# A change to a kernel

A Trainium2 kernel in Tile. Each change is traced through the code before it is run; then its result is given, and at the end why.

## The inputs

The reference program's inputs, by name, type and shape:

~~~text
x: float32 [3327, 1024]
adj: float32 [3327, 3327]
L0_gnn_adj_scaling_factor: float32 []
L0_gnn_weight: float32 [1024, 1024]
L0_gnn_wgt_alpha: float32 []
L0_gnn_act_alpha: float32 []
L0_gnn_act_alpha2: float32 []
L1_gnn_W: float32 [8, 1024, 64]
L1_gnn_a1: float32 [8, 64]
L1_gnn_a2: float32 [8, 64]
L1_gnn_W1: float32 [256, 512]
L1_gnn_b1: float32 [256]
L1_gnn_W2: float32 [256, 256]
L1_gnn_b2: float32 [256]
L1_gnn_W3: float32 [512, 256]
L1_gnn_b3: float32 [512]
L1_gnn_W4: float32 [1024, 512]
L1_gnn_b4: float32 [1024]
~~~

## The kernel

This version passes the check below.

~~~python
from contextlib import ExitStack
import concourse.bass as bass
import concourse.tile as tile
from concourse import mybir
from concourse._compat import with_exitstack
from concourse.masks import make_identity
F32 = mybir.dt.float32
BF16 = mybir.dt.bfloat16
F32R = mybir.dt.float32r
U8 = mybir.dt.uint8
AF = mybir.ActivationFunctionType
ALU = mybir.AluOpType
AX = mybir.AxisListType
PSUM = bass.MemoryType.PSUM
DRAM = bass.MemoryType.DRAM
P = 128
N = 3327
T = (N + P - 1) // P
NP = T * P
TH = T // 2
F = 1024
KF = F // P
FC = F // 512
NH = 8
HD = 64
EMB = NH * HD
HC = HD + 1
HW = 4 * HC
NPAIR = NH // 2
D1, D2, D3 = 256, 256, 512
EPS = 1e-5
SLOPE = 0.2
ROUND = 12582912.0
QA = 15.0
QW = 7.0
SUBS = [range(0, 7), range(7, 13), range(13, 20), range(20, 26)]
def rows_of(t):
    return min(P, N - t * P)
@with_exitstack
def two_layer_kernel(
    ctx: ExitStack,
    tc: tile.TileContext,
    x: bass.AP,
    adj: bass.AP,
    adj_t: bass.AP,
    asf: bass.AP,
    w0: bass.AP,
    wgt_alpha: bass.AP,
    act_alpha: bass.AP,
    act_alpha2: bass.AP,
    w_heads: bass.AP,
    a1: bass.AP,
    a2: bass.AP,
    w1t: bass.AP,
    b1: bass.AP,
    w2t: bass.AP,
    b2: bass.AP,
    w3t: bass.AP,
    b3: bass.AP,
    w4t: bass.AP,
    b4: bass.AP,
    out: bass.AP,
):
    nc = tc.nc
    const = ctx.enter_context(tc.tile_pool(name="const", bufs=1))
    dram = ctx.enter_context(tc.tile_pool(name="dram", bufs=1, space=DRAM))
    small = ctx.enter_context(tc.tile_pool(name="small", bufs=4))
    ident = const.tile([P, P], F32, name="ident")
    make_identity(nc, ident)
    ident_b = const.tile([P, P], BF16, name="ident_b")
    nc.vector.tensor_copy(ident_b, ident)
    ones = const.tile([P, P], F32, name="ones")
    nc.gpsimd.memset(ones, 1.0)
    x1_d = dram.tile([N, F], F32, name="x1_d")
    mask_d = dram.tile([T, P, T, P], U8, name="mask_d")
    feat_d = dram.tile([NH, T, P, HW], F32, name="feat_d")
    dsum_d = dram.tile([NPAIR, T, P, HW], F32, name="dsum_d")
    src_d = dram.tile([NH, NP], F32, name="src_d")
    enc_d = dram.tile([N, EMB], F32, name="enc_d")
    ndst = const.tile([P, T, NH], F32, name="ndst")
    ratio = const.tile([P, T, NH], F32, name="ratio")
    def scalar(ap, name):
        t = const.tile([P, 1], F32, name=name)
        nc.sync.dma_start(t, ap.rearrange("(o d) -> o d", o=1).to_broadcast([P, 1]))
        return t
    def reciprocal(t, name):
        r = const.tile([P, 1], F32, name=name)
        nc.vector.reciprocal(r, t)
        return r
    def scaled(t, c, name):
        r = const.tile([P, 1], F32, name=name)
        nc.vector.tensor_scalar(r, t, c, None, ALU.mult)
        return r
    asf_t = scalar(asf, "asf_t")
    wa_t = scalar(wgt_alpha, "wa_t")
    aa_t = scalar(act_alpha, "aa_t")
    aa2_t = scalar(act_alpha2, "aa2_t")
    r_asf = reciprocal(asf_t, "r_asf")
    r_wa = reciprocal(wa_t, "r_wa")
    r_aa = reciprocal(aa_t, "r_aa")
    r_aa2 = reciprocal(aa2_t, "r_aa2")
    act_delta = scaled(aa_t, 1.0 / QA, "act_delta")
    wgt_delta = scaled(wa_t, 1.0 / QW, "wgt_delta")
    sup_delta = scaled(aa2_t, 1.0 / QA, "sup_delta")
    def inverse_std(var, n, eps, tag):
        v = small.tile([P, 1], F32, tag=f"{tag}v", name=f"{tag}v")
        nc.vector.tensor_scalar(v[:n], var, eps, None, ALU.add)
        s = small.tile([P, 1], F32, tag=f"{tag}s", name=f"{tag}s")
        nc.scalar.activation(s[:n], v[:n], AF.Sqrt)
        r = small.tile([P, 1], F32, tag=f"{tag}r", name=f"{tag}r")
        nc.vector.reciprocal(r[:n], s[:n])
        q = small.tile([P, 1], F32, tag=f"{tag}q", name=f"{tag}q")
        nc.vector.scalar_tensor_tensor(q[:n], v[:n], r[:n], s[:n], ALU.mult, ALU.add)
        nc.vector.tensor_scalar(q[:n], q[:n], 0.5, None, ALU.mult)
        nc.vector.reciprocal(r[:n], q[:n])
        return r
    def normalised(dst, src, n):
        stats = small.tile([P, FC, 6], F32, tag="stats", name="stats")
        for c in range(FC):
            nc.vector.bn_stats(stats[:n, c, :], src[:n, c * 512 : (c + 1) * 512])
        mv = small.tile([P, 2], F32, tag="mv", name="mv")
        nc.vector.bn_aggr(mv[:n], stats[:n].rearrange("p c s -> p (c s)"))
        r = inverse_std(mv[:n, 1:2], n, EPS, "ln")
        nc.vector.tensor_scalar(dst[:n], src[:n], mv[:n, 0:1], r[:n], ALU.subtract, ALU.mult)
    with tc.tile_pool(name="supp", bufs=1) as supp:
        s_int = supp.tile([P, T, F], F32, name="s_int")
        with tc.tile_pool(name="wq", bufs=1) as wqp, tc.tile_pool(
            name="s1", bufs=2
        ) as s1, tc.tile_pool(name="s1_tp", bufs=2, space=PSUM) as tp_ps, tc.tile_pool(
            name="s1_mm", bufs=2, space=PSUM
        ) as mm_ps:
            w = wqp.tile([P, KF, F], F32, name="w")
            for k in range(KF):
                nc.sync.dma_start(w[:, k, :], w0[k * P : (k + 1) * P, :])
            w_int = wqp.tile([P, KF, F], BF16, name="w_int")
            def total(parts, tag):
                col = small.tile([P, 1], F32, tag=f"{tag}c", name=f"{tag}c")
                nc.vector.tensor_reduce(col, parts, AX.X, ALU.add)
                ps = mm_ps.tile([P, F], F32, tag="mm", name=f"{tag}p")
                nc.tensor.matmul(ps[:, 0:1], ones, col, start=True, stop=True)
                return ps[:, 0:1]
            sums = small.tile([P, KF], F32, name="sums")
            nc.vector.tensor_reduce(sums, w, AX.X, ALU.add)
            mean = small.tile([P, 1], F32, name="mean")
            nc.vector.tensor_scalar(mean, total(sums, "wm"), 1.0 / (F * F), None, ALU.mult)
            squares = small.tile([P, KF], F32, name="squares")
            for k in range(KF):
                nc.vector.tensor_scalar(w[:, k, :], w[:, k, :], mean, None, ALU.subtract)
                sq = s1.tile([P, F], F32, tag="ws", name="sq")
                nc.scalar.activation(sq, w[:, k, :], AF.Square, accum_out=squares[:, k : k + 1])
            var = small.tile([P, 1], F32, name="var")
            nc.vector.tensor_scalar(var, total(squares, "wv"), 1.0 / (F * F - 1), None, ALU.mult)
            r_std = inverse_std(var, P, 0.0, "w")
            for k in range(KF):
                wk = w[:, k, :]
                nc.vector.tensor_scalar(wk, wk, r_std, r_wa, ALU.mult, ALU.mult)
                nc.vector.tensor_scalar(wk, wk, 1.0, -1.0, ALU.min, ALU.max)
                nc.vector.tensor_scalar(wk, wk, QW, ROUND, ALU.mult, ALU.add)
                nc.scalar.activation(w_int[:, k, :], wk, AF.Copy, bias=-ROUND)
            for t in range(T):
                n = rows_of(t)
                xt = s1.tile([P, F], F32, name="xt", bufs=3)
                nc.sync.dma_start(xt[:n], x[t * P : t * P + n, :])
                normalised(xt, xt, n)
                nc.vector.tensor_scalar(xt[:n], xt[:n], 0.0, r_aa[:n], ALU.max, ALU.mult)
                nc.vector.tensor_scalar(xt[:n], xt[:n], 1.0, QA, ALU.min, ALU.mult)
                xq = s1.tile([P, F], BF16, name="xq")
                nc.vector.tensor_scalar(xq[:n], xt[:n], ROUND, -ROUND, ALU.add, ALU.add)
                tp = tp_ps.tile([P, KF, P], BF16, name="tp")
                for k in range(KF):
                    nc.tensor.transpose(tp[:, k, :n], xq[:n, k * P : (k + 1) * P], ident_b[:n, :n])
                xqt = s1.tile([P, KF, P], BF16, name="xqt")
                nc.scalar.copy(xqt[:, :, :n], tp[:, :, :n])
                mm = mm_ps.tile([P, F], F32, tag="mm", name="mm")
                for c in range(FC):
                    for k in range(KF):
                        nc.tensor.matmul(
                            mm[:n, c * 512 : (c + 1) * 512],
                            xqt[:, k, :n],
                            w_int[:, k, c * 512 : (c + 1) * 512],
                            start=(k == 0),
                            stop=(k == KF - 1),
                        )
                st = s_int[:n, t, :]
                nc.scalar.activation(st, mm[:n], AF.Copy, scale=act_delta[:n])
                nc.vector.tensor_scalar(st, st, wgt_delta[:n], 0.0, ALU.mult, ALU.max)
                nc.vector.tensor_scalar(st, st, r_aa2[:n], 1.0, ALU.mult, ALU.min)
                nc.vector.tensor_scalar(st, st, QA, ROUND, ALU.mult, ALU.add)
                nc.scalar.activation(st, st, AF.Copy, bias=-ROUND)
        with tc.tile_pool(name="wh", bufs=1) as whp, tc.tile_pool(
            name="at", bufs=2
        ) as atp, tc.tile_pool(name="s2", bufs=2) as s2, tc.tile_pool(
            name="s2_mm", bufs=2, space=PSUM
        ) as mm_ps, tc.tile_pool(name="s2_tp", bufs=2, space=PSUM) as tp_ps, tc.tile_pool(
            name="s2_wh", bufs=2, space=PSUM
        ) as wh_ps:
            whead = whp.tile([P, KF, EMB], F32, name="whead")
            nc.sync.dma_start(whead, w_heads.rearrange("(k p) e -> p k e", p=P))
            a1_t = whp.tile([P, EMB], F32, name="a1_t")
            nc.sync.dma_start(a1_t, a1.partition_broadcast(P))
            a2_t = whp.tile([P, EMB], F32, name="a2_t")
            nc.sync.dma_start(a2_t, a2.partition_broadcast(P))
            def heads(t, h):
                n = rows_of(t)
                ht = s2.tile([P, KF, P], F32, name="ht", bufs=1)
                for g in range(KF // 4):
                    tp = tp_ps.tile([P, 4, P], F32, tag="tp2", name="tp2")
                    for q in range(4):
                        k = 4 * g + q
                        nc.tensor.transpose(tp[:, q, :n], h[:n, k * P : (k + 1) * P], ident[:n, :n])
                    nc.scalar.activation(ht[:, 4 * g : 4 * g + 4, :n], tp[:, :, :n], AF.Relu)
                whm = wh_ps.tile([P, EMB], F32, name="whm")
                for k in range(KF):
                    nc.tensor.matmul(
                        whm[:n], ht[:, k, :n], whead[:, k, :], start=(k == 0), stop=(k == KF - 1)
                    )
                wht = s2.tile([P, EMB], F32, name="wht")
                nc.scalar.copy(wht[:n], whm[:n])
                src = small.tile([P, NH], F32, name="src")
                if n < P:
                    nc.vector.memset(src, 0.0)
                dst = small.tile([P, NH], F32, name="dst")
                for a_t, e in ((a1_t, src), (a2_t, dst)):
                    prod = s2.tile([P, EMB], F32, name="prod", bufs=1)
                    nc.vector.tensor_tensor(prod[:n], wht[:n], a_t[:n], ALU.mult)
                    nc.vector.tensor_reduce(
                        e[:n], prod[:n].rearrange("p (h d) -> p h d", d=HD), AX.X, ALU.add
                    )
                nc.vector.tensor_scalar(ndst[:n, t], dst[:n], -1.0, None, ALU.mult)
                nc.scalar.activation(ratio[:, t], src, AF.Exp, scale=1.0 - SLOPE)
                sp = tp_ps.tile([P, 4, P], F32, tag="tp2", name="sp")
                nc.tensor.transpose(sp[:NH, 0, :], src, ident)
                srct = s2.tile([NH, P], F32, name="srct")
                nc.scalar.copy(srct, sp[:NH, 0, :])
                nc.gpsimd.dma_start(src_d[:, t * P : (t + 1) * P], srct)
                ft = s2.tile([P, NH, 2, HC], F32, name="ft", bufs=1)
                wh3 = wht.rearrange("p (h d) -> p h d", d=HD)
                for q, slope in enumerate((1.0, SLOPE)):
                    nc.scalar.activation(ft[:n, :, q, HD], dst[:n], AF.Exp, scale=slope)
                    nc.vector.tensor_tensor(
                        ft[:n, :, q, :HD],
                        wh3[:n],
                        ft[:n, :, q, HD:].to_broadcast([n, NH, HD]),
                        ALU.mult,
                    )
                fw = s2.tile([P, NH, 2, 2 * HC], F32R, name="fw", bufs=1)
                f2 = ft.rearrange("p h q c -> p h (q c)")
                nc.scalar.copy(fw[:n, :, 0], f2[:n])
                nc.vector.tensor_tensor(fw[:n, :, 1], f2[:n], fw[:n, :, 0].bitcast(F32), ALU.subtract)
                dw = s2.tile([P, NPAIR, 2, 2, HC], F32R, name="dw", bufs=1)
                for q in range(2):
                    nc.scalar.copy(
                        dw[:n, :, q],
                        fw[:n, :, q, HC:].bitcast(F32).rearrange("p (g e) c -> p g e c", e=2),
                    )
                nc.gpsimd.dma_start(
                    feat_d[:, t, :n].rearrange("h p c -> p h c"), fw[:n].rearrange("p h q c -> p h (q c)")
                )
                nc.gpsimd.dma_start(
                    dsum_d[:, t, :n].rearrange("g p c -> p g c"),
                    dw[:n].bitcast(F32).rearrange("p g q e c -> p g (q e c)"),
                )
            before = None
            for t in range(T):
                n = rows_of(t)
                at = atp.tile([P, T, P], F32, name="at")
                nc.sync.dma_start(at, adj_t[t])
                mk = s2.tile([P, T, P], U8, name="mk")
                nc.gpsimd.tensor_scalar(mk, at, 0.0, None, ALU.is_gt)
                if n < P:
                    nc.gpsimd.memset(mk[:, :, n:], 1)
                nc.gpsimd.dma_start(mask_d[t], mk)
                xt = s2.tile([P, F], F32, name="xt2")
                nc.sync.dma_start(xt[:n], x[t * P : t * P + n, :])
                mm = mm_ps.tile([P, F], F32, name="mm2")
                for j in range(T):
                    m = rows_of(j)
                    for c in range(FC):
                        nc.tensor.matmul(
                            mm[:n, c * 512 : (c + 1) * 512],
                            at[:m, j, :n],
                            s_int[:m, j, c * 512 : (c + 1) * 512],
                            start=(j == 0),
                            stop=(j == T - 1),
                        )
                y = s2.tile([P, F], F32, name="y")
                nc.scalar.activation(y[:n], mm[:n], AF.Copy, scale=r_asf[:n])
                nc.vector.tensor_scalar(y[:n], y[:n], asf_t[:n], sup_delta[:n], ALU.mult, ALU.mult)
                nc.vector.tensor_tensor(xt[:n], xt[:n], y[:n], ALU.add)
                nc.gpsimd.dma_start(x1_d[t * P : t * P + n, :], xt[:n])
                normalised(y, xt, n)
                if before is not None:
                    heads(*before)
                before = (t, y)
            heads(*before)
    with tc.tile_pool(name="mask", bufs=1) as maskp, tc.tile_pool(
        name="fw", bufs=3
    ) as fwp, tc.tile_pool(name="mf", bufs=2) as mfp, tc.tile_pool(name="md", bufs=2) as mdp, tc.tile_pool(
        name="sel", bufs=4
    ) as selp, tc.tile_pool(name="s3", bufs=1) as s3, tc.tile_pool(
        name="s3_acc", bufs=7, space=PSUM
    ) as acc_ps, tc.tile_pool(name="s3_m", bufs=1, space=PSUM) as m_ps:
        def features(ap):
            f = fwp.tile([P, T, HW], F32R, tag="f", name="f")
            last = rows_of(T - 1)
            nc.sync.dma_start(f[:, : T - 1].bitcast(F32), ap[: T - 1].rearrange("t p c -> p t c"))
            nc.sync.dma_start(f[:last, T - 1].bitcast(F32), ap[T - 1, :last])
            return f
        def all_edges(g, blocks, masks):
            dw = features(dsum_d[g])
            parts = mdp.tile([P, len(blocks), 2, 2 * HC], F32, tag="parts", name="parts", bufs=1)
            md = mdp.tile([P, len(blocks), 2 * HC], F32, tag="md", name="md")
            state = {}
            def step(i, j):
                if j % TH == 0:
                    state["mf"] = mfp.tile([P, TH, P], F32R, tag="mf", name="mf")
                    nc.scalar.copy(state["mf"], masks[i][:, j : j + TH, :])
                if j == 0:
                    state["ps"] = m_ps.tile([P, 2, 2 * HC], F32, tag="mps", name="mps")
                m = rows_of(j)
                nc.tensor.matmul(
                    state["ps"].rearrange("p q c -> p (q c)"),
                    state["mf"][:m, j % TH, :],
                    dw[:m, j, :],
                    start=(j == 0),
                    stop=(j == T - 1),
                )
                if j == T - 1:
                    nc.scalar.copy(parts[:, i], state["ps"])
                    if i == len(blocks) - 1:
                        nc.vector.tensor_tensor(md, parts[:, :, 0], parts[:, :, 1], ALU.add)
            steps = [(lambda i=i, j=j: step(i, j)) for i in range(len(blocks)) for j in range(T)]
            return md, steps
        def attend(h, f, sub, mask, md):
            nb = len(sub)
            lo_i = sub[0] * P
            srow = s3.tile([P, 7, P], F32, tag="srow", name="srow", bufs=2)
            nc.sync.dma_start(
                srow[:, :nb].rearrange("p b i -> p (b i)"),
                src_d[h, lo_i : lo_i + nb * P].partition_broadcast(P),
            )
            accs = [acc_ps.tile([P, HW], F32, tag="acc", name="acc") for _ in sub]
            for j in range(T):
                m = rows_of(j)
                sel = selp.tile([P, 7, P], F32R, tag="sel", name="sel")
                nc.vector.scalar_tensor_tensor(
                    sel[:m, :nb],
                    srow[:m, :nb],
                    ndst[:m, j, h : h + 1],
                    mask[:m, :, j, :],
                    ALU.is_gt,
                    ALU.mult,
                )
                for b in range(nb):
                    nc.tensor.matmul(
                        accs[b], sel[:m, b, :], f[:m, j, :], start=(j == 0), stop=(j == T - 1)
                    )
                yield
            xs = s3.tile([P, 7, 2, 2 * HC], F32, tag="xs", name="xs")
            for b in range(nb):
                nc.scalar.copy(xs[:, b], accs[b].rearrange("p (q c) -> p q c", q=2))
            su = s3.tile([P, 7, 2, HC], F32, tag="su", name="su", bufs=2)
            s2d = su.rearrange("p b q c -> p b (q c)")
            nc.vector.tensor_tensor(s2d[:, :nb], xs[:, :nb, 0], xs[:, :nb, 1], ALU.add)
            up, dn = su[:, :nb, 0], su[:, :nb, 1]
            rt = ratio[:, sub[0] : sub[0] + nb, h : h + 1]
            nc.vector.tensor_tensor(up, up, rt.to_broadcast([P, nb, HC]), ALU.mult)
            nc.vector.tensor_tensor(dn, md, dn, ALU.subtract)
            nc.vector.tensor_tensor(up, up, dn, ALU.add)
            rs = small.tile([P, 7, 1], F32, tag="rs", name="rs")
            nc.vector.reciprocal(rs[:, :nb], up[:, :, HD:])
            ht = s3.tile([P, 7, HD], F32, tag="ht3", name="ht3", bufs=2)
            nc.vector.tensor_tensor(
                ht[:, :nb], up[:, :, :HD], rs[:, :nb].to_broadcast([P, nb, HD]), ALU.mult
            )
            ex = s3.tile([P, 7, HD], F32, tag="ex", name="ex")
            nc.vector.tensor_scalar(ex[:, :nb], ht[:, :nb], 0.0, None, ALU.min)
            nc.scalar.activation(ex[:, :nb], ex[:, :nb], AF.Exp)
            nc.vector.scalar_tensor_tensor(ht[:, :nb], ex[:, :nb], -1.0, ht[:, :nb], ALU.add, ALU.max)
            full = nb if sub[-1] < T - 1 else nb - 1
            cols = slice(h * HD, (h + 1) * HD)
            nc.gpsimd.dma_start(
                enc_d[lo_i : lo_i + full * P, cols].rearrange("(b p) d -> p b d", p=P), ht[:, :full]
            )
            if full < nb:
                n = rows_of(T - 1)
                nc.gpsimd.dma_start(enc_d[lo_i + full * P :, cols], ht[:n, full])
        for c in range(2):
            subs = SUBS[2 * c : 2 * c + 2]
            blocks = [t for sub in subs for t in sub]
            first = blocks[0]
            masks = []
            for sub in subs:
                mask = maskp.tile([P, len(sub), T, P], U8, tag=f"mask{len(sub)}", name="mask")
                for b, t in enumerate(sub):
                    nc.sync.dma_start(mask[:, b], mask_d[t])
                masks.append(mask)
            by_block = [mask[:, b] for mask, sub in zip(masks, subs) for b in range(len(sub))]
            md, steps = all_edges(0, blocks, by_block)
            for step in steps:
                step()
            for g in range(NPAIR):
                after = all_edges(g + 1, blocks, by_block) if g + 1 < NPAIR else (None, [])
                pending = list(after[1])
                n_steps, done, taken = 2 * 2 * T, 0, 0
                for e in range(2):
                    h = 2 * g + e
                    f = features(feat_d[h])
                    for sub, mask in zip(subs, masks):
                        r = slice(sub[0] - first, sub[0] - first + len(sub))
                        for _ in attend(h, f, sub, mask, md[:, r, e * HC : (e + 1) * HC]):
                            done += 1
                            upto = len(pending) * done // n_steps
                            for step in pending[taken:upto]:
                                step()
                            taken = upto
                md = after[0]
    with tc.tile_pool(name="mw", bufs=1) as mw, tc.tile_pool(name="s4", bufs=2) as s4, tc.tile_pool(
        name="s4_ps", bufs=4, space=PSUM
    ) as ps_p, tc.tile_pool(name="s4_o", bufs=2, space=PSUM) as o_ps:
        def weight(ap, k, m, name):
            wt = mw.tile([P, k, m], F32, name=name)
            nc.sync.dma_start(wt, ap.rearrange("(k p) m -> p k m", p=P))
            return wt
        def bias(ap, m, name):
            bt = mw.tile([P, m], F32, name=name)
            with nc.allow_non_contiguous_dma(reason="a bias of a few hundred elements"):
                nc.sync.dma_start(bt, ap.rearrange("(m p) -> p m", p=P))
            return bt
        w1, bb1 = weight(w1t, EMB // P, D1, "w1"), bias(b1, D1 // P, "bb1")
        w2, bb2 = weight(w2t, D1 // P, D2, "w2"), bias(b2, D2 // P, "bb2")
        w3, bb3 = weight(w3t, D2 // P, D3, "w3"), bias(b3, D3 // P, "bb3")
        w4 = weight(w4t, D3 // P, F, "w4")
        bb4 = mw.tile([P, F], F32, name="bb4")
        nc.sync.dma_start(bb4, b4.partition_broadcast(P))
        def dense(xt, k_n, wt, bt, m_n, cols, tag):
            yt = s4.tile([P, m_n, 512], F32, tag=tag, name=tag)
            for m in range(m_n):
                ps = ps_p.tile([P, 512], F32, tag="ps", name=f"{tag}_ps")
                for k in range(k_n):
                    nc.tensor.matmul(
                        ps[:, :cols],
                        wt[:, k, m * P : (m + 1) * P],
                        xt[:, k, :cols],
                        start=(k == 0),
                        stop=(k == k_n - 1),
                    )
                nc.scalar.activation(
                    yt[:, m, :cols], ps[:, :cols], AF.Relu, bias=bt[:, m : m + 1]
                )
            return yt
        for t0 in range(0, T, 4):
            tiles = range(t0, min(t0 + 4, T))
            cols = sum(rows_of(t) for t in tiles)
            enc = s4.tile([P, 4, EMB], F32, name="enc")
            x1 = s4.tile([P, 4, F], F32, name="x1")
            for q, t in enumerate(tiles):
                n = rows_of(t)
                nc.sync.dma_start(enc[:n, q, :], enc_d[t * P : t * P + n, :])
                nc.sync.dma_start(x1[:n, q, :], x1_d[t * P : t * P + n, :])
            enct = s4.tile([P, EMB // P, 512], F32, name="enct")
            for k in range(EMB // P):
                tp = ps_p.tile([P, 512], F32, tag="ps", name="tp4")
                for q, t in enumerate(tiles):
                    n = rows_of(t)
                    nc.tensor.transpose(
                        tp[:, q * P : q * P + n], enc[:n, q, k * P : (k + 1) * P], ident[:n, :n]
                    )
                nc.vector.tensor_copy(enct[:, k, :cols], tp[:, :cols])
            h1 = dense(enct, EMB // P, w1, bb1, D1 // P, cols, "h1")
            h2 = dense(h1, D1 // P, w2, bb2, D2 // P, cols, "h2")
            h3 = dense(h2, D2 // P, w3, bb3, D3 // P, cols, "h3")
            for q, t in enumerate(tiles):
                n = rows_of(t)
                ps = o_ps.tile([P, F], F32, name="o")
                for c in range(FC):
                    for k in range(D3 // P):
                        nc.tensor.matmul(
                            ps[:n, c * 512 : (c + 1) * 512],
                            h3[:, k, q * P : q * P + n],
                            w4[:, k, c * 512 : (c + 1) * 512],
                            start=(k == 0),
                            stop=(k == D3 // P - 1),
                        )
                yo = s4.tile([P, F], F32, name="yo")
                nc.vector.tensor_tensor(yo[:n], ps[:n], bb4[:n], ALU.add)
                nc.vector.tensor_tensor(yo[:n], yo[:n], x1[:n, q, :], ALU.add)
                nc.gpsimd.dma_start(out[t * P : t * P + n, :], yo[:n])
def kernel(**inputs):
    import numpy as np
    import concourse.bacc as bacc
    from concourse.bass_utils import run_bass_kernel_spmd
    a = {name: np.asarray(v) for name, v in inputs.items()}
    adj_t = np.pad(a["adj"].T, ((0, NP - N), (0, NP - N)))
    given = {
        "x": a["x"],
        "adj": np.pad(a["adj"], ((0, 0), (0, NP - N))),
        "adj_t": adj_t.reshape(T, P, T, P).transpose(2, 1, 0, 3),
        "asf": a["L0_gnn_adj_scaling_factor"].reshape(1),
        "w0": a["L0_gnn_weight"],
        "wgt_alpha": a["L0_gnn_wgt_alpha"].reshape(1),
        "act_alpha": a["L0_gnn_act_alpha"].reshape(1),
        "act_alpha2": a["L0_gnn_act_alpha2"].reshape(1),
        "w_heads": a["L1_gnn_W"].transpose(1, 0, 2).reshape(F, EMB),
        "a1": a["L1_gnn_a1"].reshape(EMB),
        "a2": a["L1_gnn_a2"].reshape(EMB),
        "w1t": a["L1_gnn_W1"].T,
        "b1": a["L1_gnn_b1"],
        "w2t": a["L1_gnn_W2"].T,
        "b2": a["L1_gnn_b2"],
        "w3t": a["L1_gnn_W3"].T,
        "b3": a["L1_gnn_b3"],
        "w4t": a["L1_gnn_W4"].T,
        "b4": a["L1_gnn_b4"],
    }
    nc = bacc.Bacc("TRN2", target_bir_lowering=False, num_devices=1)
    arrays, args = {}, []
    for name, v in given.items():
        v = np.ascontiguousarray(v)
        arrays[f"in_{name}"] = v
        args.append(
            nc.dram_tensor(f"in_{name}", v.shape, mybir.dt.from_np(v.dtype), kind="ExternalInput").ap()
        )
    args.append(nc.dram_tensor("out_0", (N, F), F32, kind="ExternalOutput").ap())
    with tile.TileContext(nc) as tc:
        two_layer_kernel(tc, *args)
    return run_bass_kernel_spmd(nc, [arrays], core_ids=[0]).results[0]["out_0"]
~~~

## The check

Each version is built for the chip and then run in the instruction-level simulator with its race detector on. The run must end, and the outputs must be finite and agree with the reference within bounds. A version can fail by a data race, a semaphore race, a deadlock, NaN or inf, wrong values, a read of memory that it has not written, or a refusal by the build. The simulator fills memory that was never written with NaN and refuses most reads of bytes that still belong to an earlier tile. Tile gives a tile its slot at its first write; tiles of one tag take their slots in the order in which the code first writes them, while other ready work may be reordered; a deadlock over slots is found when the kernel is built.

## Change 1, to the kernel above

~~~diff
--- before.py
+++ after.py
@@ -27,6 +27,7 @@
 HC = HD + 1
 HW = 4 * HC
 NPAIR = NH // 2
+GT = 4
 D1, D2, D3 = 256, 256, 512
 EPS = 1e-5
 SLOPE = 0.2
@@ -103,16 +104,14 @@
     wgt_delta = scaled(wa_t, 1.0 / QW, "wgt_delta")
     sup_delta = scaled(aa2_t, 1.0 / QA, "sup_delta")
     def inverse_std(var, n, eps, tag):
-        v = small.tile([P, 1], F32, tag=f"{tag}v", name=f"{tag}v")
-        nc.vector.tensor_scalar(v[:n], var, eps, None, ALU.add)
-        s = small.tile([P, 1], F32, tag=f"{tag}s", name=f"{tag}s")
-        nc.scalar.activation(s[:n], v[:n], AF.Sqrt)
-        r = small.tile([P, 1], F32, tag=f"{tag}r", name=f"{tag}r")
-        nc.vector.reciprocal(r[:n], s[:n])
-        q = small.tile([P, 1], F32, tag=f"{tag}q", name=f"{tag}q")
-        nc.vector.scalar_tensor_tensor(q[:n], v[:n], r[:n], s[:n], ALU.mult, ALU.add)
-        nc.vector.tensor_scalar(q[:n], q[:n], 0.5, None, ALU.mult)
-        nc.vector.reciprocal(r[:n], q[:n])
+        v, s, r, q = (small.tile([P, n], F32, tag=tag + c, name=tag + c) for c in "vsrq")
+        nc.vector.tensor_scalar(v, var, eps, None, ALU.add)
+        nc.scalar.activation(s, v, AF.Sqrt)
+        nc.vector.reciprocal(r, s)
+        nc.vector.tensor_tensor(q, v, r, ALU.mult)
+        nc.vector.tensor_tensor(q, q, s, ALU.add)
+        nc.vector.tensor_scalar(q, q, 0.5, None, ALU.mult)
+        nc.vector.reciprocal(r, q)
         return r
     def normalised(dst, src, n):
         stats = small.tile([P, FC, 6], F32, tag="stats", name="stats")
@@ -120,7 +119,7 @@
             nc.vector.bn_stats(stats[:n, c, :], src[:n, c * 512 : (c + 1) * 512])
         mv = small.tile([P, 2], F32, tag="mv", name="mv")
         nc.vector.bn_aggr(mv[:n], stats[:n].rearrange("p c s -> p (c s)"))
-        r = inverse_std(mv[:n, 1:2], n, EPS, "ln")
+        r = inverse_std(mv[:, 1:2], 1, EPS, "ln")
         nc.vector.tensor_scalar(dst[:n], src[:n], mv[:n, 0:1], r[:n], ALU.subtract, ALU.mult)
     with tc.tile_pool(name="supp", bufs=1) as supp:
         s_int = supp.tile([P, T, F], F32, name="s_int")
@@ -130,63 +129,90 @@
             name="s1_mm", bufs=2, space=PSUM
         ) as mm_ps:
             w = wqp.tile([P, KF, F], F32, name="w")
+            w_int = wqp.tile([P, KF, F], BF16, name="w_int")
+            w_stats = wqp.tile([P, KF, FC, 6], F32, name="w_stats")
             for k in range(KF):
                 nc.sync.dma_start(w[:, k, :], w0[k * P : (k + 1) * P, :])
-            w_int = wqp.tile([P, KF, F], BF16, name="w_int")
-            def total(parts, tag):
-                col = small.tile([P, 1], F32, tag=f"{tag}c", name=f"{tag}c")
-                nc.vector.tensor_reduce(col, parts, AX.X, ALU.add)
+            def statistics(stats, src):
+                for c in range(FC):
+                    nc.vector.bn_stats(stats[:, c, :], src[:, c * 512 : (c + 1) * 512])
+            def average(col, tag):
                 ps = mm_ps.tile([P, F], F32, tag="mm", name=f"{tag}p")
                 nc.tensor.matmul(ps[:, 0:1], ones, col, start=True, stop=True)
-                return ps[:, 0:1]
-            sums = small.tile([P, KF], F32, name="sums")
-            nc.vector.tensor_reduce(sums, w, AX.X, ALU.add)
-            mean = small.tile([P, 1], F32, name="mean")
-            nc.vector.tensor_scalar(mean, total(sums, "wm"), 1.0 / (F * F), None, ALU.mult)
-            squares = small.tile([P, KF], F32, name="squares")
+                r = small.tile([P, 1], F32, name=tag)
+                nc.vector.tensor_scalar(r, ps[:, 0:1], 1.0 / P, None, ALU.mult)
+                return r
+            def normaliser(mv, n, factor, tag):
+                rs = inverse_std(mv[:, :, 1], n, EPS, tag)
+                nc.vector.tensor_scalar(rs, rs, factor, None, ALU.mult)
+                nb = small.tile([P, n], F32, tag=f"{tag}n", name=f"{tag}n")
+                nc.vector.scalar_tensor_tensor(nb, mv[:, :, 0], -1.0, rs, ALU.mult, ALU.mult)
+                return rs, nb
+            def load(ts):
+                xs = s1.tile([P, GT, F], F32, name="xs")[:, : len(ts)]
+                mv = s1.tile([P, GT, 2], F32, name="mv")[:, : len(ts)]
+                for q, t in enumerate(ts):
+                    if rows_of(t) < P:
+                        nc.vector.memset(xs[:, q], 0.0)
+                    n = rows_of(t)
+                    nc.sync.dma_start(xs[:n, q], x[t * P : t * P + n, :])
+                for q in range(len(ts)):
+                    stats = s1.tile([P, FC, 6], F32, name="stats")
+                    statistics(stats, xs[:, q])
+                    nc.vector.bn_aggr(mv[:, q], stats.rearrange("p c s -> p (c s)"))
+                return xs, normaliser(mv, len(ts), to_q, "l0")
+            to_q = scaled(r_aa, QA, "to_q")
+            to_s = const.tile([P, 1], F32, name="to_s")
+            nc.vector.tensor_tensor(to_s, act_delta, wgt_delta, ALU.mult)
+            nc.vector.tensor_scalar(to_s, to_s, r_aa2, QA, ALU.mult, ALU.mult)
             for k in range(KF):
-                nc.vector.tensor_scalar(w[:, k, :], w[:, k, :], mean, None, ALU.subtract)
-                sq = s1.tile([P, F], F32, tag="ws", name="sq")
-                nc.scalar.activation(sq, w[:, k, :], AF.Square, accum_out=squares[:, k : k + 1])
-            var = small.tile([P, 1], F32, name="var")
-            nc.vector.tensor_scalar(var, total(squares, "wv"), 1.0 / (F * F - 1), None, ALU.mult)
-            r_std = inverse_std(var, P, 0.0, "w")
+                statistics(w_stats[:, k], w[:, k, :])
+            w_mv = small.tile([P, 2], F32, name="w_mv")
+            nc.vector.bn_aggr(w_mv, w_stats.rearrange("p k c s -> p (k c s)"))
+            mean = average(w_mv[:, 0:1], "w_mean")
+            dev = small.tile([P, 1], F32, name="w_dev")
+            nc.vector.tensor_scalar(dev, w_mv[:, 0:1], mean, None, ALU.subtract)
+            nc.vector.scalar_tensor_tensor(dev, dev, dev, w_mv[:, 1:2], ALU.mult, ALU.add)
+            var = average(dev, "w_var")
+            nc.vector.tensor_scalar(var, var, F * F / (F * F - 1.0), None, ALU.mult)
+            w_rs = inverse_std(var, 1, 0.0, "w")
+            nc.vector.tensor_scalar(w_rs, w_rs, r_wa, QW, ALU.mult, ALU.mult)
             for k in range(KF):
                 wk = w[:, k, :]
-                nc.vector.tensor_scalar(wk, wk, r_std, r_wa, ALU.mult, ALU.mult)
-                nc.vector.tensor_scalar(wk, wk, 1.0, -1.0, ALU.min, ALU.max)
-                nc.vector.tensor_scalar(wk, wk, QW, ROUND, ALU.mult, ALU.add)
-                nc.scalar.activation(w_int[:, k, :], wk, AF.Copy, bias=-ROUND)
-            for t in range(T):
-                n = rows_of(t)
-                xt = s1.tile([P, F], F32, name="xt", bufs=3)
-                nc.sync.dma_start(xt[:n], x[t * P : t * P + n, :])
-                normalised(xt, xt, n)
-                nc.vector.tensor_scalar(xt[:n], xt[:n], 0.0, r_aa[:n], ALU.max, ALU.mult)
-                nc.vector.tensor_scalar(xt[:n], xt[:n], 1.0, QA, ALU.min, ALU.mult)
-                xq = s1.tile([P, F], BF16, name="xq")
-                nc.vector.tensor_scalar(xq[:n], xt[:n], ROUND, -ROUND, ALU.add, ALU.add)
-                tp = tp_ps.tile([P, KF, P], BF16, name="tp")
-                for k in range(KF):
-                    nc.tensor.transpose(tp[:, k, :n], xq[:n, k * P : (k + 1) * P], ident_b[:n, :n])
-                xqt = s1.tile([P, KF, P], BF16, name="xqt")
-                nc.scalar.copy(xqt[:, :, :n], tp[:, :, :n])
-                mm = mm_ps.tile([P, F], F32, tag="mm", name="mm")
-                for c in range(FC):
+                nc.vector.tensor_scalar(wk, wk, mean, w_rs, ALU.subtract, ALU.mult)
+                nc.vector.tensor_scalar(wk, wk, QW, -QW, ALU.min, ALU.max)
+                nc.vector.tensor_scalar(w_int[:, k, :], wk, ROUND, -ROUND, ALU.add, ALU.add)
+            groups = [range(t, min(t + GT, T)) for t in range(0, T, GT)]
+            ready = load(groups[0])
+            for i, ts in enumerate(groups):
+                xs, (rs, nb) = ready
+                if i + 1 < len(groups):
+                    ready = load(groups[i + 1])
+                for q, t in enumerate(ts):
+                    xb = s1.tile([P, F], U8, name="xb")
+                    nc.scalar.activation(
+                        xb, xs[:, q], AF.Relu, bias=nb[:, q : q + 1], scale=rs[:, q : q + 1]
+                    )
+                    xq = s1.tile([P, F], BF16, name="xq")
+                    nc.vector.tensor_scalar(xq, xb, QA, None, ALU.min)
+                    tp = tp_ps.tile([P, KF, P], BF16, name="tp")
                     for k in range(KF):
-                        nc.tensor.matmul(
-                            mm[:n, c * 512 : (c + 1) * 512],
-                            xqt[:, k, :n],
-                            w_int[:, k, c * 512 : (c + 1) * 512],
-                            start=(k == 0),
-                            stop=(k == KF - 1),
-                        )
-                st = s_int[:n, t, :]
-                nc.scalar.activation(st, mm[:n], AF.Copy, scale=act_delta[:n])
-                nc.vector.tensor_scalar(st, st, wgt_delta[:n], 0.0, ALU.mult, ALU.max)
-                nc.vector.tensor_scalar(st, st, r_aa2[:n], 1.0, ALU.mult, ALU.min)
-                nc.vector.tensor_scalar(st, st, QA, ROUND, ALU.mult, ALU.add)
-                nc.scalar.activation(st, st, AF.Copy, bias=-ROUND)
+                        nc.tensor.transpose(tp[:, k, :], xq[:, k * P : (k + 1) * P], ident_b)
+                    xqt = s1.tile([P, KF, P], BF16, name="xqt")
+                    nc.scalar.copy(xqt, tp)
+                    mm = mm_ps.tile([P, F], F32, tag="mm", name="mm")
+                    for c in range(FC):
+                        for k in range(KF):
+                            nc.tensor.matmul(
+                                mm[:, c * 512 : (c + 1) * 512],
+                                xqt[:, k, :],
+                                w_int[:, k, c * 512 : (c + 1) * 512],
+                                start=(k == 0),
+                                stop=(k == KF - 1),
+                            )
+                    sb = s1.tile([P, F], U8, name="sb")
+                    nc.scalar.activation(sb, mm, AF.Relu, scale=to_s)
+                    nc.vector.tensor_scalar(s_int[:, t, :], sb, QA, None, ALU.min)
         with tc.tile_pool(name="wh", bufs=1) as whp, tc.tile_pool(
             name="at", bufs=2
         ) as atp, tc.tile_pool(name="s2", bufs=2) as s2, tc.tile_pool(
~~~

### Trace

1. The hunks in order.
   - `GT = 4` is a new constant.
   - `inverse_std` now makes four `[P, n]` tiles of pool `small` (tags `tag` + v, s, r, q), works on all partitions, and treats n as a column count. The fused add becomes two `tensor_tensor` instructions.
   - `normalised` calls `inverse_std(mv[:, 1:2], 1, EPS, "ln")`, where it called it with `mv[:n, 1:2], n`.
   - Weight statistics use `bn_stats` into `w_stats`, then `average` through PSUM tag `mm`.
   - Loading of x goes by groups of four into `xs` and `mv` of pool `s1`, with `normaliser` giving `rs` and `nb`.
   - Quantisation goes through U8 tiles `xb` and `sb`. Transposes and matmuls cover all 128 rows, and `s_int[:, t, :]` is written whole.

2. Numbers. T = (3327 + 127) // 128 = 26; `rows_of(25)` = 3327 - 3200 = 127, and every other t gives 128. Groups are 0-3, 4-7, ..., 20-23, 24-25, seven in all, the last of length 2.

3. Weight statistics. Is the pooled variance right? `w_stats` holds 8 x 2 chunks of 512, so `w_mv` is a per-partition mean and population variance over 8192 values. `average` multiplies by `ones` and by 1/128. `dev` becomes (m_p - mean)^2 + var_p; its average is the total population variance, and `F * F / (F * F - 1.0)` turns it into the sample form of the old code. `w_rs` carries r_wa and 7, with the clamp at ±7 before rounding. Algebraically equal. Each partition of `w_mv` is written, since w has 128 full rows per k.

4. `scalar_tensor_tensor(dev, dev, dev, w_mv[:, 1:2], ...)` uses `dev` as output, input and pointer scalar on one element per partition, all SBUF. All start at partition 0, so the Trainium skill's warning on Vector inputs in different quadrants does not apply.

5. First group in `load`. `xs[:, q]` for q = 0..3 is filled by DMA at n = 128. `bn_stats` and `bn_aggr(mv[:, q], ...)` write all four columns before `mv[:, :, 1]` is read. `rs` and `nb` are [P, 4]. The middle group i = 3 (tiles 12-15) loads group 4 first: `xs` has two slots, and group 4 takes the one of group 2, whose readers are the activations of the previous trip. Those do not depend on group 4, so no slot cycle. Tags `l0r` and `l0n` have four slots and two live tiles.

6. Last group, t = 25: does row 127 of `xs` hold old data? `if rows_of(t) < P: nc.vector.memset(xs[:, q], 0.0)` writes all of it, then the DMA overwrites 127 rows; Tile orders the two writes to the same tile. Row 127 has variance 0, so v = 1e-5, finite reciprocal, `nb` = 0, `xb` = 0. The `mv` slice has length 2, both columns written. This edge is closed by the memset.

7. Values through U8. `to_q` = 15 / act_alpha is folded into `rs` and `nb`; Relu, conversion to U8, then min 15. This equals the old clip and round if conversion rounds to nearest and saturates; the Trainium skill does not say how a uint8 output converts, so a small doubt stays. `to_s` = act_delta * wgt_delta * r_aa2 * 15 matches the old chain.

8. PSUM: `tp` is 8 x 128 x 2 B = one bank, two slots; `mm` is two banks, two slots; six in total. `average` borrows `mm`, read out at once by `tensor_scalar` on Vector. Transposes output BF16 from BF16 input, on whole 128-wide blocks. Matmuls stay at 512 columns, and each opens its own bank with `start=(k == 0)`.

9. Space. Stage 1: 106496 + 32768 + 16384 + 384 + 32768 (xs) + 64 + 128 + 2048 + 4096 + 4096 + 2048 = 201280 B, plus const 3360 and small about 2944: 207584 of about 212,800. The tightest stage is the mask stage: 43264 + 81120 + 13312 + 13568 + 13536 + 14336 + 7168 + 7296 + 7296 + 3584 + 1792 = 206272, plus 3360 and 2944 = 212576, which leaves about 250 B with 32 B padding. The change adds about 448 B there (two const columns, three more small tags). It fits by this count, though the limit itself is stated only as about 208 KiB.

10. Now `normalised`, still called in stage 2 as `normalised(y, xt, n)`. Its `mv` comes from `small`, tag `mv`, four slots. Writer: `nc.vector.bn_aggr(mv[:n], ...)`. Reader: `nc.vector.tensor_scalar(v, var, eps, None, ALU.add)` with `var = mv[:, 1:2]`, all 128 partitions. Do these agree? At t = 0 n = 128: partitions 0-127 are written and read. At t = 13 the same.

11. At t = 25 n = 127. `bn_aggr` writes partitions 0-126 of the new `mv`. No memset covers partition 127; the memset of step 6 is on `xs`, a different tile. The read of `mv[:, 1:2]` takes partition 127 as well. The 26th tile of this tag takes a slot of the four that an earlier tile held (t = 21 under rotation), and that tile's full write included partition 127. So those four bytes still belong to an earlier tile when `tensor_scalar` reads them.

12. Does a later narrowing save it? `r[:n]` in the final `tensor_scalar` drops row 127 from the result, so the output value would be unharmed; but the read in step 11 has happened already. The old call passed `mv[:n, 1:2]` and sliced each tile with `[:n]`, which the new body no longer does. Tile's ordering does not write the missing bytes.

13. Other uses of the changed outputs. `s_int[:m, j, ...]` in stage 2 reads within what stage 1 wrote. `inverse_std(var, 1, 0.0, "w")` reads a whole column written by `average`. Nothing there fails.

14. Weighing: the read of partition 127 of `mv` at t = 25 happens on every schedule, since no instruction writes it under that tile. The space margin and the U8 conversion are only possible faults. The forecast is a refused read of another tile's bytes in stage 2's last layer normalisation, after stage 1 runs through.

Verdict before the run: it reads memory that it has not written, or goes out of bounds (chance of passing: 4 in 100).

### Result

The version read memory that it had not written, or went out of bounds.

~~~text
RuntimeError: Attempt to read data for sbuf tensor mv_4748 (id: 713) accessed memory that's potentially conflicting with
  - mv_4211 (line 120, id: 633)
~~~

## Trying a fix

Step 11 found it: `mv_4748` (id 713) is the `mv` of t = 25, and `mv_4211` (id 633), made at line 120 in `normalised`, is the earlier tile of tag `mv` whose bytes still fill partition 127. A short tile needs that row written before `inverse_std` reads it.

~~~diff
--- before.py
+++ after.py
@@ -119,4 +119,6 @@
             nc.vector.bn_stats(stats[:n, c, :], src[:n, c * 512 : (c + 1) * 512])
         mv = small.tile([P, 2], F32, tag="mv", name="mv")
+        if n < P:
+            nc.vector.memset(mv, 0.0)
         nc.vector.bn_aggr(mv[:n], stats[:n].rearrange("p c s -> p (c s)"))
         r = inverse_std(mv[:, 1:2], 1, EPS, "ln")
~~~

At t = 25 the memset writes all 128 partitions of `mv`, then `bn_aggr` overwrites 127 of them. Row 127 keeps variance 0, so v = 1e-5 and every value stays finite; `r[:n]` drops that row. No tile is added, so space is unchanged. The remaining risk is the final comparison, which the first fault hid: conversion to U8 through `xb` and `sb` must round and saturate as the old chain did. Chance of passing: 88 in 100.

The patched version passed the check.

The run confirms that writing row 127 of `mv` closes the refused read and that space and U8 values pass this check; the patched version was not run on a chip. The patch cures the fault: the helper now reads only written rows. It gives up nothing of the change, at the price of one small `memset` at t = 25. Passing a row count into `inverse_std` and slicing its tiles would also serve.

## Why change 1 failed

The deciding rule is stated in the check: most reads of bytes that still belong to an earlier tile are refused, and this read by `tensor_scalar` is one of them, whatever becomes of the value. Before the change, `mv[:n, 1:2]` in the call and `[:n]` on the tiles in `inverse_std` kept every read within the rows that `bn_aggr` had written.

By the code, a chip would not be harmed. Row 127 travels only through `v`, `s`, `r` and `q` in its own partition, and the last instruction takes `r[:n]`. Only the checker objects. A chip was not run.

The trace in hindsight. The forecast was right. Steps 10 and 11 decided it by setting the rows written against the rows read at n = 127, and step 12 rightly kept the later `r[:n]` from excusing the read. The rotation in step 11 points to t = 21 as the earlier tile; the message does not name the trip.

The narrow margin of step 9 was settled by the first run: that version was built, and its simulation reached stage 2, so the space fits. The U8 doubt of step 7 stayed open until the patched version passed, which settles for this check that the values stay within bounds. Neither was a fault. How a chip converts to U8 was not run.

To carry over. When a helper's row-count argument becomes a column count and its `[:n]` slices go, compare the rows each caller's producer writes with the rows the helper now reads, on the short last tile. A later slice that discards the extra row does not make its read legal under this checker.
